# A change to a kernel

A Trainium2 kernel in raw Bass. Each change is traced through the code before it is run; then its result is given, and at the end why.

## The inputs

From the reference program:

~~~python
kernel_name = 'mk_perceiver_d1_seqx_r2_65d08a'
~~~

The reference program's inputs, by name, type and shape:

~~~text
x: float32 [16, 64, 512]
ctx_1024: float32 [16, 1601, 512]
L0_xattn_Wq: float32 [512, 512]
L0_xattn_bq: float32 [512]
L0_xattn_Wk: float32 [512, 512]
L0_xattn_bk: float32 [512]
L0_xattn_Wv: float32 [512, 512]
L0_xattn_bv: float32 [512]
L0_attn_Wq: float32 [64, 512]
L0_attn_Wk: float32 [64, 512]
L0_attn_Wphi: float32 [64]
L0_attn_Wy_w: float32 [512, 512]
L0_attn_Wy_b: float32 [512]
L0_attn_We_w: float32 [512, 64]
L0_attn_We_b: float32 [512]
L0_ffn_gate_weight: float32 [8, 512]
L0_ffn_e_score_correction_bias: float32 [8]
L0_ffn_gate_proj: float32 [8, 256, 512]
L0_ffn_up_proj: float32 [8, 256, 512]
L0_ffn_down_proj: float32 [8, 512, 256]
~~~

## The kernel

This version passes the check below. Parts that the changes do not touch are left out, as marked.

~~~python
from contextlib import ExitStack
import concourse.bass as bass
from concourse import mybir
F32 = mybir.dt.float32
F32R = mybir.dt.float32r
I32 = mybir.dt.int32
ALU = mybir.AluOpType
ACT = mybir.ActivationFunctionType
AX = mybir.AxisListType
ds = bass.ds
LN_EPS = 1e-5
EPS_RHO = 1e-8
# ... lines 13 to 15 left out
P = 128
def perceiver_kernel(nc, x, ctx, ctx_t, wq, bq, wk, bk, wv_t, bv, wqk_t, wphi, wy_t, wy_b, we_t, we_b,
                     gate_t, gate_bias, gu_t, down_t, out):
    B, SQ, D = x.shape
    SK = ctx.shape[1]
    A = wphi.shape[0]
    E, _, I2 = gu_t.shape
    I = I2 // 2
    KD = D // P
    NP = B * SQ // P
    BP = P // SQ
    NCH = 4
    CW = -(-SK // NCH)
    NT = -(-SK // P)
    TAIL = SK - (NT - 1) * P
    GROUPS = [(0, 4), (4, 7), (7, 10), (10, 13)]
# ... lines 32 to 38 stand in the diff
    HALF = P // 2
    STAGE = ((0, 8), (8, 20))
    WHOLE = (5, 8)
    NTILE = STAGE[1][1]
    LOADS = []
    for lo_tile, hi_tile in STAGE:
        whole_tiles = WHOLE[len(LOADS) > 0]
        for i in range(lo_tile, hi_tile):
            LOADS += [i] * (1 if i - lo_tile < whole_tiles else 2)
    FIRST_B = LOADS.index(STAGE[1][0])
    NGU, NDN = 8, 7
    FAR = 8192.0
    DUMP = 2 * NP * P
    assert (B, SQ, D, A, NT, I) == (16, 64, 512, 64, 13, 256) and BP == 2
    def width(c):
        return min(CW, SK - c * CW)
    x_pairs = x.rearrange("(p b) s d -> p (b s) d", b=BP)
# ... lines 56 to 58 left out
    n3d = nc.dram_tensor("n3d", [NP * P, D], F32).ap()
    ys = nc.dram_tensor("ys", [DUMP + NTILE * P, D], F32).ap()
    with ExitStack() as stack:
        base = (nc.sbuf_base + 63) // 64 * 64
        cursor = [base]
        def place(name, shape, dt=F32, at=None):
            n = 4
            for s in shape[1:]:
                n *= s
            where = cursor[0] if at is None else at
            if at is None:
                cursor[0] += (n + 31) // 32 * 32
            return nc.alloc_sbuf_tensor_at(name, shape, dt, offset=where)
# ... lines 72 to 75 left out
        CHUNK = BP * KD * CW * 4
        at_keys = region(NCH * CHUNK)
        keys = place("keys", [P, NCH, BP * KD, CW], at=at_keys)
        gu_raw = [place(f"gu_raw{j}", [P, KD, I2], at=at_keys + 8192 * j) for j in range(2)]
        dn_raw = [place("dn_raw0", [P, I // P, D], at=at_keys + 32768), None,
                  place("dn_raw2", [P, I // P, D], at=at_keys + 36864), None,
                  place("dn_raw4", [P, I // P, D], at=at_keys + 28672)]
        xg = [place(f"xg{j}", [P, D], at=at_keys + 40960 + 2048 * j) for j in range(4)]
# ... lines 84 to 103 left out
        at_vals = region(BP * RING * D * 4)
        vals = place("vals", [P, RING, BP, D], at=at_vals)
        wq_sb = place("wq_sb", [P, KD, D], at=at_vals)
        wk_sb = place("wk_sb", [P, KD, D], at=at_vals + 8192)
        bq_rep = place("bq_rep", [P, KD, P], at=at_vals + 36864)
        bk_rep = place("bk_rep", [P, KD, P], at=at_vals + 32768)
        v_rep = place("v_rep", [P, D], at=at_vals + 34816)
        gu_raw += [place(f"gu_raw{j}", [P, KD, I2], at=at_vals + 8192 * (j - 2)) for j in (2, 3, 4)]
        dn_raw[1] = place("dn_raw1", [P, I // P, D], at=at_vals + 24576)
        dn_raw[3] = place("dn_raw3", [P, I // P, D], at=at_vals + 28672)
        dn_raw.append(place("dn_raw5", [P, I // P, D], at=at_vals + 36864))
        at_proj = region(4 * KD * D * 4)
        wv_hi = place("wv_hi", [P, KD, D], F32R, at=at_proj)
        wv_lo = place("wv_lo", [P, KD, D], F32R, at=at_proj + 8192)
        wv_raw = place("wv_raw", [P, KD, D], F32, at=at_proj + 8192)
        wy_hi = place("wy_hi", [P, KD, D], F32R, at=at_proj + 16384)
        wy_lo = place("wy_lo", [P, KD, D], F32R, at=at_proj + 24576)
        wy_raw = place("wy_raw", [P, KD, D], F32, at=at_proj + 24576)
        dn_raw.append(place("dn_raw6", [P, I // P, D], at=at_proj + 4096))
        gu_raw += [place(f"gu_raw{j}", [P, KD, I2], at=at_proj + 8192 * (j - 4)) for j in (5, 6, 7)]
        xt_f = [place("xt_f0", [P, KD, P], at=at_vals + 32768), place("xt_f1", [P, KD, P], at=at_proj)]
        got = [None, place("got1", [P, NP, D], at=at_proj + 16384)]
        at_plane = region(SQ * SQ * 4)
        plane = place("plane", [P, SQ * SQ], at=at_plane)
        got[0] = place("got0", [P, NP, D], at=at_plane)
# ... lines 129 to 131 left out
        rows = place("rows", [P, NP * D])
        rows3 = rows[:, :].rearrange("p (n d) -> p n d", d=D)
        at_probs = cursor[0]
        m_hi = place("m_hi", [P, KD, D], F32R, at=at_probs)
        m_lo = place("m_lo", [P, KD, D], F32R, at=at_probs + 8192)
# ... lines 137 to 145 left out
        for j, (name, n) in enumerate((("choice0", 4 * E), ("kept0", 4 * E), ("rank0", 4 * E), ("grp0", 4 * E // 2),
                                       ("grank0", 4 * E // 2), ("gmask0", 4 * E // 2), ("index0", 4 * E), ("higher0", 4))):
            early[name] = place(name, [P, n], at=at_probs + 128 * j)
        at_probs_t = cursor[0]
        probs_t = place("probs_t", [P, NT, P])
        x3t.append(place("x3t3", [P, KD, P], at=at_probs_t))
        x3t += x3t_mid + x3t_late
        o_sb = [place(f"o_sb{j}", [P, D], at=at_probs_t + 2048 * j) for j in range(2)]
        x_in = place("x_in", [P, D])
        norm = place("norm", [P, D])
        nt_hi = place("nt_hi", [P, KD, P], F32R)
        nt_lo = place("nt_lo", [P, KD, P], F32R)
        nt_f = place("nt_f", [P, KD, P])
        ew = place("ew", [P, SQ])
        q2 = place("q2", [P, SQ])
        k2 = place("k2", [P, SQ])
        mask = place("mask", [P, 2, NP, E])
        small = {"score": place("score", [P, NP * E])}
# ... lines 164 to 176 stand in the diff
        at_exs = region(4096)
# ... lines 178 to 189 stand in the diff
                        ("den1", 1), ("rden", 1)):
            small[name] = place(name, [P, n])
        small["gbias"] = place("gbias", [P, E])
        small["before"] = place("before", [P, E * E])
        small["expert_no"] = place("expert_no", [P, E])
        small["picked"] = place("picked", [P, (NP + 1) * E])
        lower = place("lower", [P, P])
        ones_sq = place("ones_sq", [P, P])
        gate_sb = place("gate_sb", [P, KD, E])
        row_i = place("row_i", [P, NTILE], I32)
        token_i = place("token_i", [P, NTILE], I32)
        expert_i = place("expert_i", [P, len(LOADS)], I32)
        w12 = place("w12", [P, 2 * NP])
        for name, n in (("choice1", 2 * E), ("grp1", E), ("grank1", E), ("gmask1", E), ("kept1", 2 * E), ("rank1", 2 * E),
                        ("index1", 2 * E), ("higher1", 2), ("s12", 2 * NP), ("wsum", NP), ("winv", NP),
                        ("score_m", 2 * NP * E)):
            small[name] = place(name, [P, n], at=at_late[0])
# ... lines 207 to 209 left out
        ps = stack.enter_context(nc.psum_tensor("ps", [P, 8, 512], F32))
        TRA, TRB, OUT, ACC = 4, 5, 6, 7
# ... lines 212 to 216 left out
        wv_in, wy_in, small_in = sem("wv_in"), sem("wy_in"), sem("small_in")
# ... lines 218 to 230 left out
        pool_const, bk_rep_ok, phi_ok, bwe_ok, vec_const = (sem("pool_const"), sem("bk_rep_ok"), sem("phi_ok"),
                                                            sem("bwe_ok"), sem("vec_const"))
# ... lines 233 to 248 left out
        n_tr, n_f, n_hi, n_lo, qk_mm, qk_ok, vy_mm, vy_ok = (sem("n_tr"), sem("n_f"), sem("n_hi"), sem("n_lo"),
                                                             sem("qk_mm"), sem("qk_ok"), sem("vy_mm"), sem("vy_ok"))
# ... lines 251 to 254 left out
        ex_tr, ex_t_ok, spread, prod, ew_red, ew_ok, den_mm, den_ok, rden_ok, part_mm, tmp_ok, x2_ok = (
            sem("ex_tr"), sem("ex_t_ok"), sem("spread"), sem("prod"), sem("ew_red"), sem("ew_ok"), sem("den_mm"),
            sem("den_ok"), sem("rden_ok"), sem("part_mm"), sem("tmp_ok"), sem("x2_ok"))
# ... lines 258 to 269 left out
        COUNT_BANK = (XT, ACC)
        LOGIT_BANK = (OUT, GU, TRB)
        IDS_BANK = (GU, OUT)
        SPREAD = [0, 1, 2, 3]
        X3_BANK = [ACC, TRB, ACC, TRA, GU, XT, ACC, TRA]
        LATE_SPREAD = [TRA, ACC, OUT, TRB]
        def loads_of(i):
            return [n for n, tile in enumerate(LOADS) if tile == i]
        def last_pair(t):
            return isinstance(t, int) and t == NP - 1
        def spread_bank(p, c):
            if last_pair(p):
# ... lines 282 to 287 left out
        def row(p):
            return rows[:, ds(p * D, D)]
# ... lines 290 to 299 left out
        def _(sp):
# ... lines 301 to 306 left out
            def load_keys(p, c):
                if not (isinstance(p, int) and p == 0):
                    sp.wait_ge(scored, p * NCH - NCH + c + 1)
                sp.dma_start(keys[:, c, :, 0:width(c)],
                             ctx_t_rows[:, ds(p * (BP * KD), BP * KD), c * CW:c * CW + width(c)]
                             ).then_inc(keys_in[c], 16)
            def load_vals(p, g):
# ... lines 314 to 319 left out
                for b in range(BP):
                    full = hi - lo if hi < NT else hi - lo - 1
                    start = (p * BP + b) * SK
# ... lines 323 to 419 left out
            sp.wait_ge(expert_ok, 2)
            for n in range(FIRST_B, len(LOADS)):
                e.append(expert_of(n))
                load_gu(n, e[n])
                if n > FIRST_B:
                    load_dn(n - 1, e[n - 1])
            load_dn(len(LOADS) - 1, e[len(LOADS) - 1])
            stored(NTILE - 1)
            for c in range(4):
                load_first(c)
                load_second(c)
            for t in range(NP):
                store_rows(t)
            sp.wait_ge(out_done, NP * 16)
        @block.gpsimd
# ... lines 435 to 446 stand in the diff
            pool.affine_select(out=bf, in_=bf, compare_op=ALU.is_gt, fill=0.0, base=0,
# ... lines 448 to 454 stand in the diff
                                       pattern=[[-2, 2], [-32, 4], [0, A]], channel_multiplier=1
                                       ).then_inc(pool_const, 1)
            v = small["low_rows"][:, :].rearrange("p (j r) -> p j r", j=4)
            pool.affine_select(out=v, in_=v, compare_op=ALU.not_equal, fill=-1.0, base=-LOW,
                               pattern=[[-32, 4], [-1, 4]], channel_multiplier=1).then_inc(pool_const, 1)
            pool.memset(lower[:], 1.0).then_inc(pool_const, 1)
            pool.memset(ones_sq[:], 1.0).then_inc(pool_const, 1)
            pool.memset(small["picked"][:], 0.0).then_inc(pool_const, 1)
            pool.iota(small["expert_no"][:], [[1, E]], base=0, channel_multiplier=0,
                      allow_small_or_imprecise_dtypes=True).then_inc(pool_const, 1)
            pool.wait_ge(pool_const, POOL_CONSTS + 4)
            pool.affine_select(out=lower[:], in_=lower[:], compare_op=ALU.is_gt, fill=0.0, base=0,
                               pattern=[[1, P]], channel_multiplier=-1).then_inc(pool_const, 1)
            def pair_inputs(p):
                if not (isinstance(p, int) and p == 0):
# ... lines 470 to 475 left out
            pool.wait_ge(small_in, 16 * 9)
# ... lines 477 to 481 left out
            pool.iota(small["iota_p"][:], [[1, HALF]], base=0, channel_multiplier=0,
                      allow_small_or_imprecise_dtypes=True).then_inc(plan_const, 1)
            pool.iota(small["half_at"][:], [[HALF, 24]], base=0, channel_multiplier=0,
                      allow_small_or_imprecise_dtypes=True).then_inc(plan_const, 1)
            pool.iota(small["chunk_at"][:], [[P, E + 1]], base=0, channel_multiplier=0,
                      allow_small_or_imprecise_dtypes=True).then_inc(plan_const, 1)
            pool.iota(small["dump_at"][:], [[HALF, 2 * NTILE]], base=DUMP, channel_multiplier=1,
                      allow_small_or_imprecise_dtypes=True).then_inc(plan_const, 1)
            for g in range(2):
                pool.iota(small[f"token_id{g}"][:], [[NP * P, 2], [P, NP]], base=-DUMP - P * STAGE[g][0], channel_multiplier=1,
                          allow_small_or_imprecise_dtypes=True).then_inc(plan_const, 1)
            wanted = small["wanted"][:, :].rearrange("p (n s) -> p n s", s=2)
# ... lines 494 to 529 left out
            for i in range(8, NTILE):
                if i + 5 < NTILE:
                    gather(i + 5)
                scatter(i)
        @block.scalar
        def _(act):
            for k in range(KD):
                act.dma_start(wk_sb[:, k, :], wk[k * P:(k + 1) * P, :]).then_inc(wqk_in[k], 16)
                if k == 0:
                    act.dma_start(small["bq_c"][:], bq).then_inc(bias_in, 16)
                    act.dma_start(small["bk_c"][:], bk).then_inc(bias_in, 16)
            act.dma_start(bv_b[:], bv.partition_broadcast(P)).then_inc(small_in, 16)
            act.dma_start(bwe_b[:], we_b.partition_broadcast(P)).then_inc(small_in, 16)
            act.dma_start(tmp[:], wy_b.partition_broadcast(P)).then_inc(small_in, 16)
            act.dma_start(small["gbias"][:], gate_bias.partition_broadcast(P)).then_inc(small_in, 16)
# ... lines 545 to 551 stand in the diff
                act.activation(out_ap, var_ap, ACT.Sqrt, bias=small["eps_ln"][:, 0:1]).then_inc(done, 1)
            act.wait_ge(ln1_stat, NP)
            root_of_var(small["sd1"][:], small["mv1"][:, :].rearrange("p (n t) -> p n t", t=2)[:, :, 1], ln1_sd)
            for m in range(KD):
                act.wait_ge(m_mm, m + 1)
                act.copy(m_hi[:, m, :], ps[:, m, :]).then_inc(m_hi_ok, 1)
            for t in range(NP):
                act.wait_ge(ln1_tr, t + 1)
                act.copy((x1t_hi if t < 4 else x1t_hi2)[:, :, (t % 4) * P:(t % 4 + 1) * P],
                         ps[:, OUT + t % 2, :].rearrange("p (k n) -> p k n", k=KD)).then_inc(ln1_hi, 1)
            act.wait_ge(wv_in, 16)
            act.copy(wv_hi[:], wv_raw[:]).then_inc(wsplit_hi, 1)
            act.wait_ge(wy_in, 16)
            act.copy(wy_hi[:], wy_raw[:]).then_inc(wsplit_hi, 1)
            act.wait_ge(pool_const, POOL_CONSTS)
            act.copy(sel[:], sel_f[:]).then_inc(sel_ok, 1)
            def exp_scores(p):
                if not (isinstance(p, int) and p == 0):
                    act.wait_ge(probs_tr, p * 4)
                    act.wait_ge(rinv_step, p * 2)
                act.wait_ge(ebias_ok, p + 1)
                if isinstance(p, int) and p == NP - 2:
                    act.wait_ge(logit_mm, 3)
                for c in range(NCH):
                    act.activation(probs[:, c * CW:c * CW + width(c)], ps[:, c, 0:width(c)], ACT.Exp,
                                   bias=small["ebias"][:, 0:1], accum_out=small["sums"][:, c:c + 1]
                                   ).then_inc(exp_done, 1)
            def copy_norm_t(p):
                act.wait_ge(n_tr, p + 1)
                v = ps[:, TRA, :].rearrange("p (k n) -> p k n", k=KD)
                act.copy(nt_f[:], v).then_inc(n_f, 1)
# ... lines 583 to 589 stand in the diff
                    full = hi - lo if hi < NT else hi - lo - 1
                    act.wait_ge(probs_tr, p * 4 + g + 1)
                    ins = act.copy(probs_t[:, lo:lo + full, :],
                                   ps[:, TRB, 0:full * P].rearrange("p (k n) -> p k n", n=P))
                    if hi == NT:
                        ins = act.copy(probs_t[0:TAIL, NT - 1, :], ps[0:TAIL, TRB, full * P:(full + 1) * P])
                    ins.then_inc(pt_act, 1)
            def root_half(p, h):
                if last_pair(p):
                    act.wait_ge((relu_act, relu_ok)[h], (1, 2 * NP - 1)[h])
                else:
                    act.wait_ge(relu_ok, p * 2 + h + 1)
                v = plane[:, h * 2048:(h + 1) * 2048]
                act.activation(v, v, ACT.Sqrt, bias=small["eps_rho"][:, 0:1]).then_inc(root_ok, 1)
            def relu_first(p):
# ... lines 605 to 607 left out
            def copy_o_t(p):
                act.wait_ge(o_tr, p + 1)
                act.copy(nt_hi[:], ps[:, TRA, :].rearrange("p (k n) -> p k n", k=KD)).then_inc(o_hi, 1)
            def exp_pairwise(p):
# ... lines 612 to 614 left out
                act.copy(ex_hi[:], ex[:]).then_inc(ex_hi_ok, 1)
            def root2(p):
                act.wait_ge(ln2_stat, p * 2 + 2)
                root_of_var(small["sd2"][:], small["mv2"][:, 1:2], ln2_sd)
            def root3(lo, hi):
                act.wait_ge(ln3_stat, hi)
                root_of_var(small["sd3"][:, lo:hi],
                            small["mv3"][:, :].rearrange("p (n t) -> p n t", t=2)[:, lo:hi, 1], ln3_sd)
            def copy_x3(t):
# ... lines 624 to 626 left out
                act.copy(x3t[t][:], x3_bank(t)).then_inc(x3_f, 1)
            def gate_score(g):
                lo, hi = SETS[g]
                act.wait_ge(logit_mm, hi)
                act.activation(small["score"][:, lo * E:hi * E], ps[:, LOGIT_BANK[g], 0:(hi - lo) * E], ACT.Sigmoid
                               ).then_inc(score_ok, 1)
            def copy_x(i):
# ... lines 634 to 640 left out
                act.copy(xt_f[i % 2][:], ps[:, XT, :].rearrange("p (k n) -> p k n", k=KD)).then_inc(xt_f_ok, 1)
# ... lines 642 to 646 left out
            def copy_ht(i):
# ... lines 648 to 650 left out
                act.copy(ht[i % 2][:], ps[:, HT, 0:I].rearrange("p (n q) -> p n q", q=P)).then_inc(ht_ok, 1)
            def evict_o(i):
# ... lines 653 to 655 left out
                act.copy(o_sb[i % 2][:], ps[:, O, :]).then_inc(o_ok, 1)
            def both(t, cross, pairwise):
# ... lines 658 to 671 left out
                if pairwise:
                    root_half(t - 1, 0)
                    root_half(t - 1, 1)
# ... lines 675 to 690 left out
            copy_vy(6)
            copy_x3(4)
            copy_x3(5)
            copy_probs_t(7, (3,))
            gate_score(1)
            root_half(6, 0)
            root_half(6, 1)
            exp_pairwise(6)
            copy_o_t(7)
            root2(7)
            copy_norm_t(7)
            copy_x(0)
            silu(0)
            copy_x(1)
            relu_first(7)
            root_half(7, 0)
            copy_ht(0)
            copy_vy(7)
            root_half(7, 1)
            root3(6, 7)
            copy_x(2)
            silu(1)
            exp_pairwise(7)
            evict_o(0)
            copy_ht(1)
            silu(2)
            copy_x(3)
            evict_o(1)
            copy_ht(2)
            copy_x(4)
            silu(3)
            evict_o(2)
            copy_x3(6)
            copy_ht(3)
            root3(7, 8)
            copy_x(5)
# ... lines 727 to 737 left out
            evict_o(5)
            copy_ht(6)
            silu(7)
            evict_o(6)
            copy_ht(7)
            copy_x(8)
            evict_o(7)
            for i in range(8, NTILE):
                silu(i)
                if i + 1 < NTILE:
                    copy_x(i + 1)
                if i > 8:
                    evict_o(i - 1)
                copy_ht(i)
            evict_o(NTILE - 1)
# ... lines 753 to 764 stand in the diff
                ins = dve.tensor_scalar(bk_rep[:, k, :], bk_rep[:, k, :], sm["bk_c"][:, k:k + 1], None, ALU.mult)
            ins.then_inc(bk_rep_ok, 1)
            for t in range(NP):
                if t == 0:
                    dve.wait_ge(x_all_in, 16)
                elif t == NP // 2:
                    dve.wait_ge(x_all_in2, 16)
                dve.bn_stats(sm["st1"][:, 6 * t:6 * t + 6], rows3[:, t, :]).then_inc(ln1_rs, 1)
            for t in range(NP):
                dve.wait_ge(ln1_rs, t + 1)
                dve.bn_aggr(sm["mv1"][:, 2 * t:2 * t + 2], sm["st1"][:, 6 * t:6 * t + 6]).then_inc(ln1_stat, 1)
            dve.wait_ge(ln1_sd, 1)
            dve.reciprocal(sm["rs1"][:], sm["sd1"][:]).then_inc(ln1_rs, 1)
            dve.wait_ge(ln1_rs, NP + 1)
            for t in range(NP):
# ... lines 780 to 785 left out
            for t in range(NP):
# ... lines 787 to 789 left out
                elif t == 4:
                    dve.wait_ge(bias_mm, 1)
                    dve.tensor_copy(sm["kbias"][:], ps[:, TRB, :].rearrange("p (m n) -> p m n", n=P)[:, :, 0]
                                    ).then_inc(bias_ok, 1)
                elif t == 5:
                    dve.wait_ge(bias_mm, 2)
                    dve.tensor_copy(sm["c0"][:], ps[:, TRA, 0:1]).then_inc(bias_ok, 1)
# ... lines 797 to 799 left out
                dve.tensor_tensor(lo[:, :, at], ps[:, OUT + t % 2, :].rearrange("p (k n) -> p k n", k=KD),
# ... lines 801 to 803 left out
            for t in range(NP):
                dve.tensor_tensor_reduce(out=ex[:], in0=rows3[:, t, :],
                                         in1=v_rep[:], scale=1.0, scalar=0.0, op0=ALU.mult, op1=ALU.add,
                                         accum_out=sm["cq"][:, t:t + 1]).then_inc(cq_ok, 1)
                dve.wait_ge(cq_ok, t + 1)
            dve.tensor_scalar(sm["cq"][:], sm["cq"][:], sm["c0"][:, 0:1], None, ALU.add).then_inc(cq_ok, 1)
            for h in range(2):
                for m in range(KD):
                    dve.wait_ge(q_mm, h * KD + m + 1)
                    dve.tensor_scalar(rows3[:, 4 * h:4 * h + 4, m * P:(m + 1) * P],
                                      ps[:, 4 * h + m, :].rearrange("p (t n) -> p t n", t=4), sm["kbias"][:, m:m + 1], None,
# ... lines 815 to 819 left out
            dve.wait_ge(small_in, 16 * 9)
            dve.wait_ge(pool_const, POOL_CONSTS)
            dve.reduce_sum(sm["minus_low"][:], sm["low_rows"][:], AX.X).then_inc(low_rows_ok, 1)
            for b in range(BP):
                for g in range(2):
                    for at in (g * 2 + b, LOW + g * 2 + b):
                        dve.tensor_copy(phi_sel[b * A:(b + 1) * A, g, at:at + 1], sm["phi_c"][b * A:(b + 1) * A, :]
# ... lines 827 to 833 left out
            def row_max(p):
# ... lines 835 to 837 left out
                dve.tensor_tensor(sm["smax"][:], sm["mx1"][:], sm["cq"][:, ds(p, 1)], ALU.add).then_inc(max_step, 1)
# ... lines 839 to 841 left out
                dve.tensor_tensor(sm["ebias"][:], sm["cq"][:, ds(p, 1)], sm["smax"][:], ALU.subtract
                                  ).then_inc(ebias_ok, 1)
            def denominators(p):
                dve.wait_ge(den_mm, p + 1)
                dve.tensor_copy(sm["den"][:], ps[:, TRB, 0:1]).then_inc(den_ok, 1)
# ... lines 847 to 850 left out
            def finish_pair(p):
                dve.wait_ge(part_mm, p + 1)
                dve.scalar_tensor_tensor(out=tmp[:], in0=bwe_b[:], scalar=sm["den"][:, 0:1], in1=ps[:, OUT, :],
# ... lines 854 to 865 left out
            def copy_qk(p):
# ... lines 867 to 869 left out
                for b in range(BP):
                    dve.tensor_copy(q2[b * A:(b + 1) * A, :], ps[0:A, TRB, b * SQ:(b + 1) * SQ])
                    ins = dve.tensor_copy(k2[b * A:(b + 1) * A, :], ps[A:2 * A, TRB, b * SQ:(b + 1) * SQ])
                ins.then_inc(qk_ok, 1)
            def sum_half(p, h):
                dve.wait_ge(qk_ok, p + 1)
                n = SQ // 2
                z = plane[:, h * n * SQ:(h + 1) * n * SQ].rearrange("p (i j) -> p i j", j=SQ)
                dve.tensor_tensor(z, q2[:, h * n:(h + 1) * n].unsqueeze(2).to_broadcast([P, n, SQ]),
                                  k2[:, :].unsqueeze(1).to_broadcast([P, n, SQ]), ALU.add).then_inc(z_ok, 1)
# ... lines 880 to 889 left out
            def normalise(p):
# ... lines 891 to 896 left out
                dve.tensor_scalar(norm[:], ps[:, OUT, :], sm["rinv"][:, 0:1], None, ALU.mult).then_inc(attended_ok, 1)
# ... lines 898 to 901 left out
            def pairwise_softmax(p):
                dve.wait_ge(s16_mm, p + 1)
                v = ps[:, TRB, :].rearrange("p (i j) -> p i j", j=SQ)
                dve.reduce_max(sm["mx16"][:], v, AX.X).then_inc(s16_max, 1)
                dve.wait_ge(s16_max, p + 1)
                dve.tensor_tensor(ex[:, :].rearrange("p (i j) -> p i j", j=SQ), v,
                                  sm["mx16"][:, :].unsqueeze(2).to_broadcast([P, 8, SQ]), ALU.subtract
# ... lines 909 to 913 left out
            def add_x(p):
                dve.wait_ge(vproj, p + 1)
                dve.wait_ge(xb_ready, p + 1)
                dve.wait_ge(q_ready, p + 1)
                dve.tensor_tensor(row(p), ps[:, ACC, :], x_in[:], ALU.add).then_inc(x1_ok, 1)
            def stats2(p):
                wait_apart(dve, x1_ok, p + 1)
                dve.bn_stats(sm["st2"][:], row(p)).then_inc(ln2_stat, 1)
                wait_apart(dve, ln2_stat, p * 2 + 1)
                dve.bn_aggr(sm["mv2"][:], sm["st2"][:]).then_inc(ln2_stat, 1)
            def norm2(p):
                dve.wait_ge(ln2_sd, p + 1)
                dve.reciprocal(sm["rs2"][:], sm["sd2"][:]).then_inc(ln2_rs, 1)
                dve.wait_ge(ln2_rs, p + 1)
                dve.tensor_scalar(norm[:], row(p), sm["mv2"][:, 0:1], sm["rs2"][:, 0:1], ALU.subtract, ALU.mult
                                  ).then_inc(ln2_ok, 1)
            def gather_ex_t(p):
# ... lines 931 to 937 stand in the diff
                        ins = dve.tensor_copy(dst, src)
                ins.then_inc(ex_t_ok, 1)
            def products(p, lo, hi):
                for c in range(lo, hi):
                    dve.wait_ge(spread, p * NC8 + c + 1)
                    v = plane[:, c * 512:(c + 1) * 512]
                    dve.scalar_tensor_tensor(out=v, in0=v, scalar=-ROOT_EPS_RHO, in1=ps[:, spread_bank(p, c), :],
                                             op0=ALU.add, op1=ALU.mult).then_inc(prod, 1)
            def sum_products(p, half):
                dve.wait_ge(prod, p * NC8 + (half + 1) * NC8 // 2)
                h = SQ // 2
                dve.reduce_sum(ew[:, half * h:(half + 1) * h],
                               plane[:, half * h * SQ:(half + 1) * h * SQ].rearrange("p (i j) -> p i j", j=SQ),
# ... lines 951 to 958 stand in the diff
                for t in range(lo, hi):
                    dve.bn_aggr(sm["mv3"][:, 2 * t:2 * t + 2], sm["st3"][:, 6 * t:6 * t + 6]).then_inc(ln3_stat, 1)
            def inverse3(lo, hi, part):
                dve.wait_ge(ln3_sd, part)
                dve.reciprocal(sm["rs3"][:, lo:hi], sm["sd3"][:, lo:hi]).then_inc(ln3_rs, 1)
                dve.wait_ge(ln3_rs, part)
            def apply3(t):
                dve.wait_ge(x2_ok, t + 1)
                dve.tensor_scalar(rows3[:, t, :], rows3[:, t, :], sm["mv3"][:, 2 * t:2 * t + 1],
                                  sm["rs3"][:, t:t + 1], ALU.subtract, ALU.mult).then_inc(ln3_ok, 1)
            def restore(t):
                if t == 0:
                    dve.wait_ge(n3_out, 16 * NP)
                    dve.wait_ge(x3_tr, NP)
                dve.tensor_scalar(rows3[:, t, :], rows3[:, t, :], sm["sd3"][:, t:t + 1], sm["mv3"][:, 2 * t:2 * t + 1],
# ... lines 974 to 994 left out
            def pick(g):
# ... lines 996 to 1002 left out
                dve.wait_ge(pool_const, GATE_CONSTS)
# ... lines 1004 to 1037 left out
                dve.tensor_tensor(sm["after"][:], sm["base"][:, 0:E], sm["parts"][:, 0:E], ALU.add)
# ... lines 1039 to 1339 left out
        def _(pe):
# ... lines 1341 to 1347 left out
            def turn_rows(t):
# ... lines 1349 to 1351 left out
                for k in range(KD):
                    ins = pe.transpose(ps[:, OUT + t % 2, k * P:(k + 1) * P], rows3[:, t, k * P:(k + 1) * P], ident[:])
                ins.then_inc(ln1_tr, 1)
            def wk_bias(m):
                for k in range(KD):
                    ins = pe.matmul(ps[:, TRB, m * P:(m + 1) * P], wk_sb[:, k, m * P:(m + 1) * P], bq_rep[:, k, :],
# ... lines 1358 to 1361 left out
            pe.wait_ge(pool_const, POOL_CONSTS)
# ... lines 1363 to 1382 left out
            for h, (hi, lo) in enumerate(((x1t_hi, x1t_lo), (x1t_hi2, x1t_lo2))):
# ... lines 1384 to 1390 left out
                    ins.then_inc(q_mm, 1)
            def scores(p, chunks):
                if 0 in chunks:
                    pe.wait_ge(q_ready, p + 1)
                for c in chunks:
                    pe.wait_ge(keys_in[c], p * 16 + 16)
                    if isinstance(p, int) and p == 0:
                        pe.wait_ge(q_ok, c + 1)
                    elif isinstance(p, int) and p == 1:
                        pe.wait_ge(exp_done, c + 1)
                    else:
                        pe.wait_ge(prod, p * NC8 - 2 * NC8 + c + 5)
                    for k in range(KD):
                        for b in range(BP):
                            ins = pe.matmul(ps[b * SQ:(b + 1) * SQ, c, 0:width(c)],
# ... lines 1406 to 1423 stand in the diff
                for k in range(KD):
                    ins = pe.transpose(ps[:, TRA, k * P:(k + 1) * P], norm[:, k * P:(k + 1) * P], ident[:])
                ins.then_inc(n_tr, 1)
            def pairwise_qk(p):
                pe.wait_ge(n_f, p + 1)
                if isinstance(p, int) and p == NP - 3:
                    pe.wait_ge(x3_f, 2)
                if not (isinstance(p, int) and p == 0):
                    pe.wait_ge(den_ok, p * 2)
                else:
                    pe.wait_ge(pt_act, 2)
                for k in range(KD):
                    ins = pe.matmul(ps[:, TRB, 0:P], wqk_sb[:, k, :], nt_f[:, k, :], start=(k == 0),
                                    stop=(k == KD - 1))
                ins.then_inc(qk_mm, 1)
            def values_y(p):
# ... lines 1440 to 1445 left out
                for k in range(KD):
                    ins = split3(pe, ps[:, ACC, :], nt_hi[:, k, :], nt_lo[:, k, :], wy_hi[:, k, :], wy_lo[:, k, :],
# ... lines 1448 to 1471 left out
            def attend(p, g, tiles=None):
# ... lines 1473 to 1482 left out
                for n in range(lo, hi):
                    w = P if n < NT - 1 else TAIL
                    for b in range(BP):
                        ins = pe.matmul(ps[b * SQ:(b + 1) * SQ, OUT, :], probs_t[0:w, n, b * SQ:(b + 1) * SQ],
# ... lines 1487 to 1494 left out
            def pairwise_scores(p):
                if isinstance(p, int) and p == 0:
                    pe.wait_ge(phi_ok, 8)
                if not (isinstance(p, int) and p == NP - 1):
                    pe.wait_ge(pt_act, p * 2 + 4)
                for c in range(NC8):
                    if c % 4 == 0:
                        pe.wait_ge(root_ok, p * 2 + c // 4 + 1)
                    j = c % 4
                    ins = pe.matmul(ps[32 * j:32 * j + 32, TRB, :], phi_sel[:, c // 4, :],
                                    plane[:, c * 512:(c + 1) * 512], start=(c < 4), stop=(c >= 4))
                ins.then_inc(s16_mm, 1)
            def project(p):
                pe.wait_ge(o_hi, p + 1)
                if isinstance(p, int) and p == 0:
                    pe.wait_ge(wsplit_lo, 1)
                else:
                    pe.wait_ge(vy_ok, p)
                for k in range(KD):
                    pe.matmul(ps[:, ACC, :], nt_hi[:, k, :], wv_hi[:, k, :], start=(k == 0), stop=False)
                    pe.matmul(ps[:, ACC, :], nt_hi[:, k, :], wv_lo[:, k, :], start=False, stop=False)
                pe.wait_ge(o_lo, p + 1)
                for k in range(KD):
                    ins = pe.matmul(ps[:, ACC, :], nt_lo[:, k, :], wv_hi[:, k, :], start=False, stop=(k == KD - 1))
                ins.then_inc(vproj, 1)
            def turn_ex(p):
                pe.wait_ge(s16_exp, p + 1)
                for m in range(4):
                    ins = pe.transpose(ps[:, TRB, m * P:(m + 1) * P], ex[:, m * P:(m + 1) * P], ident[:])
                ins.then_inc(ex_tr, 1)
            def spread_ex(p, lo, hi):
                if lo == 0:
                    pe.wait_ge(ex_parts_ok, p + 1)
                    if last_pair(p):
                        pe.wait_ge(vy_ok, NP)
                        pe.wait_ge(x2_ok, NP - 1)
                        pe.wait_ge(ex_t_ok, NP)
                    else:
                        pe.wait_ge(exp_done, p * NCH + 2 * NCH)
                if isinstance(p, int) and p == 0:
                    pe.wait_ge(sel_ok, 1)
                back = 2 if isinstance(p, int) and p == NP - 2 else 4
                for c in range(lo, hi):
                    if c >= back:
                        pe.wait_ge(prod, p * NC8 + c - back + 1)
                    pe.matmul(ps[:, spread_bank(p, c), :], sel[:, c, :], ex_parts[:], start=True, stop=True).then_inc(spread, 1)
            def turn_x3(t):
                pe.wait_ge(ln3_ok, t + 1)
                free, count = {0: (x1_ok, NP - 2), 1: (den_ok, 2 * NP - 6), 2: (x3_f, 1), 3: (n_lo, NP - 2),
                               4: (exp_done, NP * NCH), 5: (exp_done, NP * NCH), 6: (prod, NP * NC8), 7: (prod, NP * NC8)}[t]
                pe.wait_ge(free, count)
                for k in range(KD):
# ... lines 1547 to 1561 left out
            def count(g):
                lo, hi = ((0, NA), (NA, NP))[g]
                T = hi - lo
                picked = small["picked"][:, lo * E:(hi + 1) * E]
# ... lines 1566 to 1574 left out
            def ids(g):
# ... lines 1576 to 1583 left out
                grid = small["grid"][:, 0:2 * T * n].rearrange("p (n i) -> p n i", i=n)
# ... lines 1585 to 1599 left out
            def gate_up(i):
# ... lines 1601 to 1609 left out
                for k in range(KD):
                    for j, n in enumerate(loads):
# ... lines 1612 to 1625 left out
            def down(i):
                pe.wait_ge(ht_ok, i + 1)
                loads = loads_of(i)
                for n in loads:
                    pe.wait_ge(dn_in[n % NDN], 16 * (n // NDN + 1))
                if i:
                    pe.wait_ge(o_ok, i)
                rows_each = P // len(loads)
                for k in range(I // P):
                    for j, n in enumerate(loads):
                        at = slice(j * rows_each, (j + 1) * rows_each)
                        ins = pe.matmul(ps[at, O, :], ht[i % 2][:, k, at], dn_raw[n % NDN][:, k, :], start=(k == 0),
                                        stop=(k == I // P - 1))
                ins.then_inc(down_mm, 1)
            def both(t, pairwise, ending):
                first_gate = isinstance(t, int) and t == NP - 2
# ... lines 1642 to 1648 stand in the diff
                    turn_x3(0)
                    turn_x3(1)
                scores(t, (3,))
                if first_gate:
                    turn_x3(2)
                if pairwise:
                    pairwise_qk(t - 1)
                if first_gate:
                    turn_x3(3)
                    logits(0)
                    logits(1)
                    logits(2)
                if pairwise:
                    values_y(t - 1)
                if first_gate:
                    logits(3)
                turn_probs(t, pairwise)
                attend(t, 0)
                attend(t, 1)
                if pairwise:
                    pairwise_scores(t - 1)
                attend(t, 2)
                if pairwise:
                    turn_ex(t - 1)
                attend(t, 3, (GROUPS[3][0], GROUPS[3][0] + 1))
                if pairwise:
                    spread_ex(t - 1, 0, 4)
                attend(t, 3, (GROUPS[3][0] + 1, NT))
                if pairwise:
# ... lines 1678 to 1684 stand in the diff
            with pe.Fori(LOOP, NP - 2) as t:
# ... lines 1686 to 1692 stand in the diff
            pairwise_qk(6)
            values_y(6)
            turn_probs(7, True, (0, 1))
            turn_x3(4)
            turn_x3(5)
            turn_probs(7, True, (2, 3))
            logits(4)
            logits(5)
            attend(7, 0)
            attend(7, 1)
            count(0)
            pairwise_scores(6)
            attend(7, 2)
            turn_ex(6)
            attend(7, 3, (GROUPS[3][0], GROUPS[3][0] + 1))
            spread_ex(6, 0, 2)
            attend(7, 3, (GROUPS[3][0] + 1, NT))
            ids(0)
# ... lines 1711 to 1717 stand in the diff
            pairwise_qk(7)
            gate_up(0)
            turn_x(1)
            spread_ex(6, 6, NC8)
# ... lines 1722 to 1728 stand in the diff
            turn_h(1)
            gate_up(2)
            turn_ex(7)
            spread_ex(7, 0, 4)
            turn_x(3)
            down(1)
            spread_ex(7, 4, NC8)
            turn_h(2)
# ... lines 1737 to 1745 stand in the diff
            logits(6)
            turn_x(5)
            down(3)
            logits(7)
            turn_h(4)
            gate_up(5)
            turn_x(6)
            down(4)
            count(1)
            turn_h(5)
            gate_up(6)
            turn_x(7)
            down(5)
            ids(1)
            turn_h(6)
# ... lines 1761 to 1773 left out
def kernel(**inputs):
# ... lines 1775 to 1780 left out
    arrays = {
# ... lines 1782 to 1794 left out
        "we_t": laid(i["L0_attn_We_w"].T),
# ... lines 1796 to 1808 left out
~~~

## The check

Each version is built for the chip and then run in the instruction-level simulator with its race detector on. The run must end, and the outputs must be finite and agree with the reference within bounds. A version can fail by a data race, a semaphore race, a deadlock, NaN or inf, wrong values, a read of memory that it has not written, or a refusal by the build. The simulator fills memory that was never written with NaN and refuses most reads of bytes that still belong to an earlier tile. The race detector takes semaphore waits and drains, with what follows from them, as order. Queue order serves between TensorE's matmuls and transposes, except in the row-tile case below; on another engine it does not order a compute instruction's write after an earlier compute instruction's read, whatever the distance. It also counts as data races, when nothing orders them, two engines on one PSUM bank and 32-partition quadrant, reads included; two matmuls from different row tiles of one tiling mode into one bank and quadrant; and two Pool instructions in which different Q7 cores both read or both write the same 16 partitions, the cores being counted from each operand's start partition. A wait on an engine's compute instruction covers its earlier compute instructions. Most reads of SBUF or PSUM bytes last written under another tensor's name are refused, padding included.

## Change 1, to the kernel above

~~~diff
--- before.py
+++ after.py
@@ -32,7 +32,7 @@
     RING = 10
     NC8 = SQ * SQ // 512
     LOW = 8
-    POOL_CONSTS = 14
+    POOL_CONSTS = 13
     GATE_CONSTS = POOL_CONSTS + 5
     SETS = ((0, 4), (4, 6), (6, 8))
     NA = 6
@@ -164,13 +164,13 @@
         small.update(early)
         small.update(plan)
         assert cursor[0] >= at_probs + 24576
-        vy = place("vy", [P, D])
+        right0 = place("right0", [P, D])
         at_late = [cursor[0]]
         q_cur = place("q_cur", [P, KD, P])
         late_end = cursor[0]
         bv_b = place("bv_b", [P, D])
         bwe_b = place("bwe_b", [P, D])
-        we2 = place("we2", [P, D])
+        right1 = place("right1", [P, D])
         wqk_sb = place("wqk_sb", [P, KD, P])
         sel = place("sel", [P, NC8, P], F32R)
         ex = place("ex", [P, 512])
@@ -178,12 +178,11 @@
         ex_hi = place("ex_hi", [P, 512], F32R, at=at_exs)
         ex_parts = place("ex_parts", [P, 512], F32R, at=at_exs + 2048)
         sel_f = place("sel_f", [P, NC8, P], at=at_exs)
-        ex_t = place("ex_t", [P, P])
-        ew_t = place("ew_t", [P, P])
+        left = place("left", [P, P])
         ident = place("ident", [P, P])
         phi_sel = place("phi_sel", [P, 2, 32])
         tmp = place("tmp", [P, D])
-        for name, n in (("ones", 2), ("bq_c", KD), ("bk_c", KD), ("kbias", KD), ("cq", NP), ("c0", 1), ("phi_c", 1),
+        for name, n in (("ones", 4), ("bq_c", KD), ("bk_c", KD), ("kbias", KD), ("cq", NP), ("c0", 1), ("phi_c", 1),
                         ("low_rows", 16), ("minus_low", 1), ("eps_ln", 1), ("eps_rho", 1), ("mx", NCH), ("mx1", 1), ("smax", 1), ("ebias", 1),
                         ("sums", NCH), ("ssum", 1), ("rinv", 1), ("st3", 6 * NP), ("mv3", 2 * NP), ("sd3", NP), ("rs3", NP), ("st1", 6 * NP), ("mv1", 2 * NP), ("sd1", NP),
                         ("rs1", NP), ("st2", 6), ("mv2", 2), ("sd2", 1), ("rs2", 1), ("mx16", 8), ("den", 1),
@@ -435,12 +434,11 @@
         def _(pool):
             pool.memset(ident[:], 0.0).then_inc(pool_const, 1)
             pool.memset(sel_f[:], 0.0).then_inc(pool_const, 1)
-            pool.memset(ex_t[:], 0.0).then_inc(pool_const, 1)
-            pool.memset(ew_t[:], 0.0).then_inc(pool_const, 1)
+            pool.memset(left[:], 0.0).then_inc(pool_const, 1)
             pool.memset(phi_sel[:], 0.0).then_inc(pool_const, 1)
             pool.memset(small["before"][:], 1.0).then_inc(pool_const, 1)
             pool.memset(small["low_rows"][:], 0.0).then_inc(pool_const, 1)
-            pool.wait_ge(pool_const, 7)
+            pool.wait_ge(pool_const, 6)
             pool.affine_select(out=ident[:], in_=ident[:], compare_op=ALU.not_equal, fill=1.0, base=0,
                                pattern=[[-1, P]], channel_multiplier=1).then_inc(pool_const, 1)
             bf = small["before"][:, :].rearrange("p (e f) -> p e f", e=E)
@@ -448,7 +446,7 @@
                                pattern=[[1, E], [-1, E]], channel_multiplier=0).then_inc(pool_const, 1)
             for low in range(2):
                 if low:
-                    pool.wait_ge(pool_const, 11)
+                    pool.wait_ge(pool_const, 10)
                 for b in range(BP):
                     v = sel_f[:, :, b * A:(b + 1) * A].rearrange("p (g j) a -> p g j a", j=4)
                     pool.affine_select(out=v, in_=v, compare_op=ALU.not_equal, fill=1.0, base=-b - LOW * low,
@@ -545,7 +543,7 @@
             act.dma_start(gate_sb[:], gate_t.rearrange("(k p) n -> p k n", p=P)).then_inc(gate_in, 16)
             act.dma_start(wqk_sb[:], wqk_t.rearrange("(k p) n -> p k n", p=P)).then_inc(small_in, 16)
             for b in range(BP):
-                act.dma_start(we2[b * A:(b + 1) * A, :], we_t).then_inc(small_in, 16)
+                act.dma_start((right1, right0)[b][b * A:(b + 1) * A, :], we_t).then_inc(small_in, 16)
                 act.dma_start(small["phi_c"][b * A:(b + 1) * A, :], wphi.rearrange("(a n) -> a n", n=1)
                               ).then_inc(small_in, 16)
             def root_of_var(out_ap, var_ap, done):
@@ -583,7 +581,8 @@
                 act.copy(nt_hi[:], v).then_inc(n_hi, 1)
             def copy_vy(p):
                 act.wait_ge(vy_mm, p + 1)
-                act.copy(vy[:], ps[:, ACC, :]).then_inc(vy_ok, 1)
+                act.copy(right0[0:SQ, :], ps[0:SQ, ACC, :])
+                act.copy(right1[SQ:P, :], ps[SQ:P, ACC, :]).then_inc(vy_ok, 1)
             def copy_probs_t(p, groups=(1, 3)):
                 for g in groups:
                     lo, hi = GROUPS[g]
@@ -753,12 +752,14 @@
         @block.vector
         def _(dve):
             sm = small
-            dve.memset(sm["ones"][:], 1.0).then_inc(vec_const, 1)
+            for b in range(BP):
+                dve.memset(sm["ones"][b * SQ:(b + 1) * SQ, 2 * b:2 * b + 2], 1.0).then_inc(vec_const, 1)
+                dve.memset(sm["ones"][b * SQ:(b + 1) * SQ, 2 - 2 * b:4 - 2 * b], 0.0).then_inc(vec_const, 1)
             dve.memset(sm["eps_ln"][:], LN_EPS).then_inc(vec_const, 1)
             dve.memset(sm["eps_rho"][:], EPS_RHO).then_inc(vec_const, 1)
             dve.memset(bk_rep[:], 1.0).then_inc(vec_const, 1)
             dve.memset(bq_rep[:], 1.0).then_inc(vec_const, 1)
-            dve.wait_ge(vec_const, 5)
+            dve.wait_ge(vec_const, 8)
             dve.wait_ge(bias_in, 32)
             for k in range(KD):
                 dve.tensor_scalar(bq_rep[:, k, :], bq_rep[:, k, :], sm["bq_c"][:, k:k + 1], None, ALU.mult)
@@ -931,7 +932,7 @@
                 dve.wait_ge(ex_tr, p + 1)
                 for b in range(BP):
                     for par in range(2):
-                        dst = ex_t[b * SQ:(b + 1) * SQ, b * SQ:(b + 1) * SQ].rearrange(
+                        dst = left[b * SQ:(b + 1) * SQ, b * SQ:(b + 1) * SQ].rearrange(
                             "p (g j m s) -> p g j m s", g=2, j=4, m=4)[:, :, :, :, par]
                         src = ps[par * SQ:(par + 1) * SQ, TRB, :].rearrange(
                             "p (m j r) -> p r j m", m=4, j=4)[:, b:b + 3:2, :, :]
@@ -951,8 +952,9 @@
                                AX.X).then_inc(ew_red, 1)
             def place_sums(p):
                 dve.wait_ge(ew_red, p * 2 + 2)
+                dve.wait_ge(den_mm, p + 1)
                 for b in range(BP):
-                    ins = dve.tensor_copy(ew_t[b * A:(b + 1) * A, b * SQ:(b + 1) * SQ], ew[b * A:(b + 1) * A, :])
+                    ins = dve.tensor_copy(left[(1 - b) * A:(2 - b) * A, b * SQ:(b + 1) * SQ], ew[b * A:(b + 1) * A, :])
                 ins.then_inc(ew_ok, 1)
             def stats3(lo, hi):
                 dve.wait_ge(st3_ok, hi)
@@ -1406,18 +1408,23 @@
                                             q_cur[:, k, b * SQ:(b + 1) * SQ], keys[:, c, b * KD + k, 0:width(c)],
                                             start=(k == 0), stop=(k == KD - 1))
                     ins.then_inc(scored, 1)
-            def first_part(p):
+            def sum_exps(p):
                 pe.wait_ge(ex_t_ok, p + 1)
                 if last_pair(p):
                     pe.wait_ge(prod, NP * NC8)
-                pe.matmul(ps[:, TRB, 0:2], ex_t[:], small["ones"][:], start=True, stop=True).then_inc(den_mm, 1)
+                for b in range(BP):
+                    ins = pe.matmul(ps[b * SQ:(b + 1) * SQ, TRB, 0:2], left[:, b * SQ:(b + 1) * SQ],
+                                    small["ones"][:, 2 * b:2 * b + 2], start=True, stop=True)
+                ins.then_inc(den_mm, 1)
+            def mix(p):
                 if not (isinstance(p, int) and p == NP - 1):
                     pe.wait_ge(attended_ok, p + 2)
                 pe.wait_ge(vy_ok, p + 1)
-                pe.matmul(ps[:, OUT, :], ex_t[:], vy[:], start=True, stop=False)
-            def second_part(p):
                 pe.wait_ge(ew_ok, p + 1)
-                pe.matmul(ps[:, OUT, :], ew_t[:], we2[:], start=False, stop=True).then_inc(part_mm, 1)
+                for b, right in enumerate((right0, right1)):
+                    ins = pe.matmul(ps[b * SQ:(b + 1) * SQ, OUT, :], left[:, b * SQ:(b + 1) * SQ], right[:],
+                                    start=True, stop=True)
+                ins.then_inc(part_mm, 1)
             def norm_t(p):
                 pe.wait_ge(ln2_ok, p + 1)
                 pe.wait_ge(o_lo, p + 1)
@@ -1642,7 +1649,7 @@
                 scores(t, (0, 1))
                 scores(t, (2,))
                 if ending:
-                    second_part(t - 2)
+                    mix(t - 2)
                 if pairwise:
                     norm_t(t - 1)
                 if first_gate:
@@ -1678,7 +1685,7 @@
                     spread_ex(t - 1, 4, NC8)
                 turn_attended(t)
                 if pairwise:
-                    first_part(t - 1)
+                    sum_exps(t - 1)
                 project(t)
             both(0, False, False)
             both(1, True, False)
@@ -1686,7 +1693,7 @@
                 both(t, True, True)
             both(NP - 2, True, True)
             scores(7, (0, 1))
-            second_part(5)
+            mix(5)
             scores(7, (2,))
             norm_t(6)
             scores(7, (3,))
@@ -1711,7 +1718,7 @@
             turn_attended(7)
             spread_ex(6, 2, 4)
             project(7)
-            first_part(6)
+            sum_exps(6)
             spread_ex(6, 4, 6)
             norm_t(7)
             turn_x(0)
@@ -1722,7 +1729,7 @@
             values_y(7)
             turn_h(0)
             gate_up(1)
-            second_part(6)
+            mix(6)
             turn_x(2)
             down(0)
             pairwise_scores(7)
@@ -1737,9 +1744,9 @@
             gate_up(3)
             turn_x(4)
             down(2)
-            first_part(7)
+            sum_exps(7)
             turn_x3(6)
-            second_part(7)
+            mix(7)
             turn_h(3)
             gate_up(4)
             turn_x3(7)
~~~

### Trace

1. The hunks, in order.
   - POOL_CONSTS goes from 14 to 13.
   - `vy` becomes `right0`, `we2` becomes `right1`; `ex_t` and `ew_t` merge into `left`; `ones` grows to 4 columns.
   - Pool drops one memset; its waits go 7→6 and 11→10.
   - The `we_t` DMAs go to `right1[0:64]` and `right0[64:128]`.
   - `copy_vy` writes `right0[0:64]` and `right1[64:128]`, with one `vy_ok` increment.
   - Vector fills `ones` with four memsets and waits `vec_const` 8.
   - `gather_ex_t` writes the diagonal blocks of `left`.
   - `place_sums` writes the off-diagonal blocks, after a new wait on `den_mm`.
   - On PE, `first_part` and `second_part` become `sum_exps` (bank TRB) and `mix` (bank OUT), at the same call sites. The read of the V/Y rows moves from the first site to the second.

2. Pool counts. Six memsets give 6. `ident` and `bf` selects give 8. `low=0` adds two, 10, which meets `pool.wait_ge(pool_const, 10)`. `low=1` gives 12, and `low_rows` 13 = POOL_CONSTS. Four more give 17 = `POOL_CONSTS + 4`, and `lower` gives 18 = GATE_CONSTS. The counts agree.

3. Vector counts. Two iterations of two memsets give 4, and `eps_ln`, `eps_rho`, `bk_rep`, `bq_rep` give 8. For b=0: `ones[0:64, 0:2]` is 1 and `ones[0:64, 2:4]` is 0. For b=1: `ones[64:128, 2:4]` is 1 and `ones[64:128, 0:2]` is 0. All 4 columns are written on all 128 partitions.

4. Is the arithmetic of the merged operand right? Column block 0 of `left` holds exps of batch 0 in rows 0:64 and, by `left[(1 - b) * A:(2 - b) * A, b * SQ:...]` with b=0, its sums in rows 64:128. `right0` holds VY rows 0:64 and `we_t` in 64:128, so the product is both terms. Block 1 has sums in rows 0:64 against `we_t` in `right1[0:64]`, and exps in 64:128 against VY. The output halves are partitions 0:64 and 64:128, different quadrants of OUT, each with its own start flag; the Trainium skill's PSUM page makes the zero region the bank times the written quadrants, so the second start leaves the first half alone.

5. Does the denominator pick up sums? For b=0, rows 64:128 meet zeros in `ones[64:128, 0:2]`; the values there are zero from the memset or finite old sums. The new `dve.wait_ge(den_mm, p + 1)` keeps this pair's sums out until both `sum_exps` matmuls are done. No NaN source appears.

6. Does the wait on `den_mm` close a cycle? `sum_exps(6)` sits before `spread_ex(6, 4, 6)` on PE and needs only `ex_t_ok` 7. `sum_exps(7)` needs `prod` 64, which comes earlier than `place_sums(7)`. In the loop, `sum_exps(t-1)` follows `turn_attended(t)`; Vector's call order against `normalise(t)` is left out, so this stays unsettled.

7. Reuse of `left`. `gather_ex_t(p+1)` waits `ex_tr` p+2. In `both(t)`, `mix(t - 2)` precedes `turn_ex(t - 1)`; at the tail, `mix(5)` precedes `turn_ex(6)` and `mix(6)` precedes `turn_ex(7)`. A wait on the later transpose covers the earlier matmuls, so this reuse is ordered.

8. OUT bank: `mix(p)` keeps `attended_ok` p+2, so the evacuation of attention for the next pair is done before it writes. The partial sum is no longer started at the first site, which only shortens the occupancy.

9. Reuse of `right0`/`right1`. Who keeps `copy_vy(p+1)` behind `mix(p)`? Its only wait is `act.wait_ge(vy_mm, p + 1)` for its own pair. First trip, t=2: `mix(0)` is issued, then `values_y(1)`, so `vy_mm` 2 covers `mix(0)`. Last trip, t=5: `mix(3)` precedes `values_y(4)`. Pair 6: `mix(5)` precedes `values_y(6)`. All of these are ordered.

10. The last pair differs. The tail on PE reads: `project(7)`, `sum_exps(6)`, `spread_ex(6, 4, 6)`, `norm_t(7)`, ..., `pairwise_qk(7)`, `gate_up(0)`, `turn_x(1)`, `spread_ex(6, 6, NC8)`, `values_y(7)`, `turn_h(0)`, `gate_up(1)`, `mix(6)`. Here `values_y(7)` comes before `mix(6)`. In the old order, `first_part(6)` read `vy` before `values_y(7)`, so `vy_mm` 8 covered that read. Now the read of pair 6's rows is in `mix(6)`, and `vy_mm` 8 says nothing of it.

11. Does another wait on Activation hold `copy_vy(7)` back? Its queue there is `silu(0)`, `copy_x(1)`, `relu_first(7)`, `root_half(7, 0)`, `copy_ht(0)`, `copy_vy(7)`. `copy_ht(0)` depends on `turn_h(0)`, issued before `mix(6)`, so it gives no cover; a hidden dependence of `turn_h(0)` on `mix(6)` would be a deadlock. The one remaining route is `finish_pair(6)` on Vector, issued ahead of the sums that feed `relu_first(7)`. That order is in omitted lines.

12. A printed line speaks to that route: `spread_ex` for the last pair waits `x2_ok` NP-1 separately from `ex_parts_ok` 8. The exps of pair 7 already follow its first root and sums, so if `finish_pair(6)` preceded those sums, that wait would be redundant. Its presence suggests no such order. Nor does `mix(6)` wait anything that excludes the copy: `vy_ok` 7 is a lower bound that 8 also meets.

13. The consequence: Activation may write `right0[0:64]` and `right1[64:128]` for pair 7 while or before PE reads pair 6's rows. `gate_up(1)`, possibly waiting for weights, stands between `turn_h(0)` and `mix(6)`, so the window is real. If the copy wins, pair 6 also gets wrong values.

14. Weighing: constants, shapes, layout and the reuse of `left` hold. The unordered write in `copy_vy(7)` against the read in `mix(6)` is the fault most likely to be reported, as a data race, ahead of any value comparison. The remaining doubt is the omitted Vector order, both for this route and for the `den_mm` wait. The forecast is a data race.

Verdict before the run: it fails with a data race (chance of passing: 7 in 100).

### Result

The version failed with a data race.

~~~text
RaceCondition: Single-core race (core 0)
READ(right0_167) without proper synchronization with prior op WRITE(right0_167) which is Activation instruction #179, but this READ is only synchronized with Activation instructions through #175.
Prior Instruction I-1520 : ACT TensorCopy wait:S[vy_mm]>=8 out=[dt.float32@right0_167_set:[[512, 64], [1, 512]]] in=[dt.float32@ps_set+3584:[[4096, 64], [1, 512]]] 
Current Instruction I-4206 :  PE Matmult wait:S[ew_ok]>=7 out=[dt.float32@ps_set+3072:[[4096, 64], [1, 512]]] in=[dt.float32@right0_167_set:[[512, 128], [1, 512]], dt.float32@left_178_set:[[128, 128], [1, 64]]] start_tensor_calc=True stop_tensor_calc=True tile_size=(128, 64) tile_position=(0, 0) 
~~~

## Trying a fix

Steps 10 and 13 found it: I-1520 (`vy_mm` 8, Activation #179) is `copy_vy(7)` writing `right0`; I-4206 (`ew_ok` 7) is `mix(6)`, synchronized only through #175. The copy must wait for `mix(6)`; waiting there leaves PE's order alone and covers `right1` too.

~~~diff
--- before.py
+++ after.py
@@ -582,4 +582,6 @@
             def copy_vy(p):
                 act.wait_ge(vy_mm, p + 1)
+                if last_pair(p):
+                    act.wait_ge(part_mm, p)
                 act.copy(right0[0:SQ, :], ps[0:SQ, ACC, :])
                 act.copy(right1[SQ:P, :], ps[SQ:P, ACC, :]).then_inc(vy_ok, 1)
~~~

`part_mm` reaches 7 only when `mix(6)` has ended, so both copies of pair 7 follow its reads; earlier pairs keep their cover from `vy_mm`. The risk is a cycle if `ew_ok` 7 or `gate_up(1)` needs `copy_vy(7)` or `root_half(7, 1)`. Later `root3(6, 7)` likely already follows `finish_pair(6)`, so only those two calls are newly held. A fault behind the first, in pair 7's tail, is the other doubt. A pass is likely. Chance of passing: 86 in 100.

The patched version passed the check.

The pass confirms that the missing wait was the fault and that holding `copy_vy(7)` behind `mix(6)` closes no cycle; the patched version was not run on a chip. It cures the race and keeps the merged operand. It holds `copy_vy(7)`, and `root_half(7, 1)` queued behind it, until `mix(6)` has ended. The forecast's place for `finish_pair(6)` is a guess at left-out lines. Issuing `mix(6)` before `values_y(7)` is another place, not run.

## Why change 1 failed

The deciding rule is the check's: a read on one engine and a write of the same bytes on another need an order that follows from waits or drains, and a lower bound such as `vy_ok` >= 7 does not hold off the next write. Before the change, `first_part(6)` read `vy` ahead of `values_y(7)` on PE, so `vy_mm` 8 covered the read.

The Trainium skill's page "Trainium Architecture — The Big Picture" also calls unsynchronised concurrent access to the same memory a real hazard. A chip would be harmed too: when the copy wins, pair 6 mixes pair 7's rows. How often it would win is not run.

The trace in hindsight. Step 10 decided it, and the message bears it out.

Steps 11 and 12 rested on omitted Vector lines. Step 12 inferred from the separate `x2_ok` wait that `finish_pair(6)` does not precede pair 7's sums. The message settles what mattered, that no ordering reached this pair of accesses. It also rules out `finish_pair(6)` ahead of those sums, provided that `relu_first(7)`, whose lines are left out, waits for them. Step 6's doubt over the `den_mm` wait is settled as well, since the patched version keeps that wait and ends. The message lists the copy as the prior operation, so in that run it came first, as in step 13's "If the copy wins"; no output values were shown. The trace named no second fault, and the patched version showed none.

To carry over. When a read of a buffer moves later in an engine's queue, compare its new place with the instruction whose semaphore releases the next write of that buffer, at each call site, including an unrolled tail where the order differs from the loop. If the read now stands behind that instruction, something else must order the write after it.
